# A change to a kernel

A Trainium2 kernel in raw Bass. Each change is traced through the code before it is run; then its result is given, and at the end why.

## The inputs

From the reference program:

~~~python
kernel_name = 'mk_adj_ffn_d2_adj_r2_6a599c'
~~~

The reference program's inputs, by name, type and shape:

~~~text
x: float32 [128, 128, 128]
adj: int32 [128, 128, 128]
L0_gnn_W: float32 [128, 128]
L0_gnn_a_1: float32 [128, 1]
L0_gnn_a_2: float32 [128, 1]
L0_gnn_a_12: float32 [128, 128]
L0_gnn_W_1: float32 [128, 128]
L0_gnn_W_2: float32 [128, 128]
L0_ffn_gate_w: float32 [128, 8]
L0_ffn_gate_b: float32 [8]
L0_ffn_w1: float32 [8, 128, 512]
L0_ffn_b1: float32 [8, 512]
L0_ffn_w2: float32 [8, 512, 128]
L0_ffn_b2: float32 [8, 128]
L1_gnn_W: float32 [128, 128]
L1_gnn_a: float32 [2, 128]
L1_gnn_bias: float32 [128]
L1_ffn_W_gat: float32 [128, 16]
L1_ffn_att_src: float32 [4, 4]
L1_ffn_att_dst: float32 [4, 4]
L1_ffn_b_gat: float32 [16]
L1_ffn_ln_gamma: float32 [16]
L1_ffn_ln_beta: float32 [16]
L1_ffn_W1: float32 [4, 128, 256]
L1_ffn_b1: float32 [4, 256]
L1_ffn_W2: float32 [4, 256, 128]
L1_ffn_b2: float32 [4, 128]
L1_ffn_edge_index: int32 [2, 524288]
~~~

## The kernel

This version passes the check below. Parts that the changes do not touch are left out, as marked.

~~~python
import math
from contextlib import ExitStack
import concourse.bass as bass
from concourse import mybir
ALU = mybir.AluOpType
ACT = mybir.ActivationFunctionType
F32 = mybir.dt.float32
BF16 = mybir.dt.bfloat16
I32 = mybir.dt.int32
U32 = mybir.dt.uint32
AX_X = mybir.AxisListType.X
P = 128
GRAPHS = NODES = FEAT = 128
PER = 4
GROUPS = GRAPHS // PER
WIDE = PER * FEAT
EPS = 1e-5
SLOPE = 0.2
TOKENS = GRAPHS * NODES
EXPERTS = 8
# ... lines 21 to 33 left out
FAN = 64
SEARCHES = 2 * NODES
HEADS = 4
TOP_EXPERTS = 4
GAT = HEADS * TOP_EXPERTS
ROW = GAT + HEADS
TAB = ROW + HEADS
WINDOW = 40
# ... lines 42 to 45 left out
UNIT = 4
UNITS = GRAPHS // UNIT
MATES = 2
PAIRS = UNIT // MATES
# ... lines 50 to 53 left out
SLOT = FEAT + 2
# ... lines 55 to 63 left out
def across(ap, n):
    return bass.AP(ap.tensor, 0, [[0, P], [1, n]])
def live(n, total=GROUPS):
    return not isinstance(n, int) or 0 <= n < total
def normalise(act, out, x, rstd, shift, g):
    for u in range(PER):
        b = g * PER + u
        last = act.activation(out[:, u, :], x[:, bass.ds(b, 1), :].rearrange("p o f -> p (o f)"), ACT.Identity,
                              bias=shift[:, bass.ds(b, 1)], scale=rstd[:, bass.ds(b, 1)])
# ... lines 73 to 76 left out
        last = dve.bn_stats(stats[:, bass.ds(q, 1), :].rearrange("p o s -> p (o s)"), x[:, bass.ds(q, 1), :].rearrange("p o f -> p (o f)"))
    return last
class Norm:
    def __init__(self, sem, tag, stats, scratch, rstd, shift, before=None):
# ... lines 81 to 86 left out
        self.stats, self.scratch, self.rstd, self.shift = stats, scratch, rstd, shift
    def dve_before_root(self, dve):
# ... lines 89 to 96 left out
        dve.scalar_tensor_tensor(s[:, 2, :], s[:, 0, :], 1.0 / FEAT, s[:, 1, :], ALU.mult, ALU.add).then_inc(self.made, 1)
# ... lines 98 to 102 left out
    def dve_behind_root(self, dve):
        s, t = self.scratch, self.stats
        dve.wait_ge(self.rooted, self.turn + 1)
        dve.reciprocal(self.rstd[:, :], s[:, 1, :]).then_inc(self.made, 1)
        dve.tensor_tensor(s[:, 0, :], t[:, :, 1], t[:, :, 4], ALU.add).then_inc(self.made, 1)
        dve.wait_ge(self.made, self.steps + 7)
        dve.scalar_tensor_tensor(self.shift[:, :], s[:, 0, :], -0.5, self.rstd[:, :], ALU.mult, ALU.mult).then_inc(self.done, 1)
class Attention:
    def __init__(self, sem, layer, x, masked, stats, rstd, shift, ident, w, view, small, banks, masked_s, key_made):
        def s(name):
            return sem(f"g{layer}_{name}")
        self.first = layer == 0
        self.x, self.masked, self.stats, self.rstd, self.shift, self.ident, self.w = x, masked, stats, rstd, shift, ident, w
# ... lines 116 to 129 stand in the diff
        self.scored, self.low_s, self.score_s, self.below_s, self.exped, self.probs_turned, self.probsT_s, self.out_s = map(
            s, ("scored", "low", "score", "below", "exped", "probs_turned", "probsT", "out"))
        self.shared, self.held, self.under_s, self.grown_s, self.elu, self.updated, self.stats_s = map(
            s, ("shared", "held", "under", "grown", "elu", "updated", "stats"))
        self.masked_s = masked_s
    def act_step(self, act, n, u):
            m, b, a, f = n - 1, n + 2, n + 3, n + 4
            if live(n):
                act.wait_ge(self.probs_turned, n + 1)
                ge(act, self.out_s, n)
                act.activation(self.probsT[:, :, :], self.b_probsT[:, :, :], ACT.Copy).then_inc(self.probsT_s, 1)
            if live(b):
                act.wait_ge(self.scored, b + 1)
                ge(act, self.score_s, b)
                act.activation(self.low[:, :, :], self.b_score[:, :, :], ACT.Copy, scale=SLOPE).then_inc(self.low_s, 1)
            if live(m) and self.first:
                act.wait_ge(self.held, m + 1)
                act.activation(self.under[:, :, :], self.out[:, :, :], ACT.Relu, scale=-1.0).then_inc(self.under_s, 1)
# ... lines 148 to 154 stand in the diff
                act.activation(self.featT[:, (u + 3) % 2, :, :], self.b_featT[:, :, :], ACT.Copy).then_inc(self.featT_s, 1)
            if live(m) and self.first:
                act.wait_ge(self.under_s, m + 1)
                ge(act, self.updated, m)
                act.activation(self.grown[:, :, :], self.under[:, :, :], ACT.Exp, scale=-1.0).then_inc(self.grown_s, 1)
            if live(f):
                ge(act, self.turned, f - 1)
                normalise(act, self.feat[:, (u + 4) % 2, :, :], self.x, self.rstd, self.shift, f).then_inc(self.normed, 1)
            if live(b):
                act.wait_ge(self.below_s, b + 1)
                ge(act, self.probs_turned, b - 1)
                for v in range(PER):
                    last = act.activation(self.probs[:, (u + 2) % 2, v, :], self.score[:, (u + 2) % 2, v, :], ACT.Exp,
                                          bias=self.below[:, (u + 2) % 2, v:v + 1])
                last.then_inc(self.exped, 1)
            if live(a) and self.first:
                act.wait_ge(self.asked, a + 1)
                ge(act, self.scored, a - 1)
                act.activation(self.queries[:, (u + 3) % 2, :, :], self.b_queries[:, :, :], ACT.Identity, bias=self.w["key_side"]).then_inc(self.queries_s, 1)
    def pe_step(self, pe, n, u, first=None, middle=None):
            w = self.w
            b, a = n + 2, n + 3
            if live(n):
# ... lines 178 to 181 left out
                for v in range(PER):
                    last = pe.transpose(self.b_probsT[:, v, :], self.probs[:, u % 2, v, :], self.ident)
                last.then_inc(self.probs_turned, 1)
            if live(b):
                f = self.featT[:, (u + 2) % 2, :, :]
                ge(pe, self.score_s, b)
                if self.first:
                    pe.wait_ge(self.masked_s, b + 1)
                pe.matmul(self.b_score[:, :, :], w["fill"], self.masked[:, bass.ds(b * PER, PER), :], start=True, stop=False)
                if self.first:
                    pe.wait_ge(self.queries_s, b + 1)
                else:
                    pe.wait_ge(self.featT_s, b + 1)
                    pe.matmul(self.b_score[:, :, :], w["key_side"], f, start=False, stop=False)
                for v in range(PER):
                    if self.first:
                        pe.matmul(self.b_score[:, v, :], self.queries[:, (u + 2) % 2, v, :], f[:, v, :], start=False, stop=False)
                    last = pe.matmul(self.b_score[:, v, :], f[:, v, :], w["query_side"], start=False, stop=(v == PER - 1))
                last.then_inc(self.scored, 1)
            if live(a):
# ... lines 202 to 205 left out
                for v in range(PER):
                    last = pe.transpose(self.b_featT[:, v, :], self.feat[:, (u + 3) % 2, v, :], self.ident)
                last.then_inc(self.turned, 1)
            if live(n):
                pe.wait_ge(self.probsT_s, n + 1)
# ... lines 211 to 218 stand in the diff
            if live(a):
                f = self.featT[:, (u + 3) % 2, :, :]
                pe.wait_ge(self.featT_s, a + 1)
                if self.first:
                    ge(pe, self.queries_s, a)
                    pe.matmul(self.b_queries[:, :, :], w["bilinear"], f, start=True, stop=True).then_inc(self.asked, 1)
                ge(pe, self.right_s, a)
                for v in range(PER):
                    last = pe.matmul(self.b_right[:, v, :, :], f[:, v, :], w["other"], start=True, stop=True)
                last.then_inc(self.righted, 1)
    def dve_held(self, dve, m):
# ... lines 230 to 244 stand in the diff
            return
        dve.wait_ge(self.low_s, b + 1)
        ge(dve, self.exped, b - 1)
        dve.tensor_tensor(self.score[:, b % 2, :, :], self.b_score[:, :, :], self.low[:, :, :], ALU.max).then_inc(self.score_s, 1)
        dve.wait_ge(self.score_s, b + 1)
        dve.tensor_reduce(self.below[:, b % 2, :], self.score[:, b % 2, :, :], AX_X, ALU.max, negate=True).then_inc(self.below_s, 1)
    def dve_biased(self, dve, a):
        if not live(a):
# ... lines 253 to 259 stand in the diff
            return
        mine = self.x[:, m * PER:(m + 1) * PER, :]
        if self.first:
            dve.wait_ge(self.grown_s, m + 1)
            dve.scalar_tensor_tensor(self.out[:, :, :], self.grown[:, :, :], -1.0, self.out[:, :, :], ALU.add, ALU.max).then_inc(self.elu, 1)
# ... lines 265 to 268 left out
class Gate:
    def __init__(self, sem, x, norms, chunk, ident, weight, bias, feat, featT, b_featT, b_out, into):
        self.normed, self.turned, self.featT_s, self.projected, self.kept = (
            sem(f"gate_{n}") for n in ("normed", "turned", "featT", "projected", "kept"))
        self.x, self.norms, self.chunk, self.ident, self.weight, self.bias, self.into = x, norms, chunk, ident, weight, bias, into
        self.feat, self.featT, self.b_featT, self.b_out = feat, featT, b_featT, b_out
    def act_normalise(self, act, g, rstd, shift):
        act.wait_ge(self.norms[g // self.chunk].done, self.norms[g // self.chunk].turn + 1)
        ge(act, self.turned, g - 1)
        normalise(act, self.feat[:, g % 2, :, :], self.x, rstd, shift, g).then_inc(self.normed, 1)
    def pe_turn(self, pe, g):
        pe.wait_ge(self.normed, g + 1)
        ge(pe, self.featT_s, g)
        for v in range(PER):
            last = pe.transpose(self.b_featT[:, v, :], self.feat[:, g % 2, v, :], self.ident)
        last.then_inc(self.turned, 1)
    def act_copy(self, act, g):
        act.wait_ge(self.turned, g + 1)
        ge(act, self.projected, g)
        act.activation(self.featT[:, :, :], self.b_featT[:, :, :], ACT.Copy).then_inc(self.featT_s, 1)
# ... lines 289 to 294 left out
    def dve_keep(self, dve, g):
        dve.wait_ge(self.projected, g + 1)
        at = g % self.chunk * PER
        dve.tensor_tensor(self.into[:, at:at + PER, :], self.b_out[:, :, :], self.bias.unsqueeze(1).to_broadcast([P, PER, EXPERTS]),
                          ALU.add).then_inc(self.kept, 1)
class Projection:
    def __init__(self, sem, tag, x, rstd, shift, ident, weight, cols, into, view, banks, lo=0, turned_in=(0, 1), put_in=(2, 3)):
        self.feat, self.featT = view(lo, 2, PER, FEAT), view(lo + 1024, 2, PER, NODES)
        self.b_featT, self.b_out = ([banks[:, k, :].rearrange("p (v i) -> p v i", v=PER) for k in pair] for pair in (turned_in, put_in))
        self.ahead = len(set(turned_in))
        self.normed, self.turned, self.featT_s, self.projected, self.kept = (
            sem(f"{tag}_{n}") for n in ("normed", "turned", "featT", "projected", "kept"))
        self.x, self.rstd, self.shift, self.ident, self.weight, self.cols, self.into = x, rstd, shift, ident, weight, cols, into
    def act_step(self, act, n, u):
            a, f = n + 1, n + 2
            if live(a):
                act.wait_ge(self.turned, a + 1)
                ge(act, self.projected, a - 1)
                act.activation(self.featT[:, (u + 1) % 2, :, :], self.b_featT[(u + 1) % 2][:, :, :], ACT.Copy).then_inc(self.featT_s, 1)
            if live(f):
                ge(act, self.turned, f - 1)
                normalise(act, self.feat[:, u % 2, :, :], self.x, self.rstd, self.shift, f).then_inc(self.normed, 1)
    def pe_step(self, pe, n, u):
            a = n + 1
            if live(a):
                pe.wait_ge(self.normed, a + 1)
                ge(pe, self.featT_s, a - self.ahead + 1)
                for v in range(PER):
                    last = pe.transpose(self.b_featT[(u + 1) % 2][:, v, :], self.feat[:, (u + 1) % 2, v, :], self.ident)
                last.then_inc(self.turned, 1)
            if live(n):
                pe.wait_ge(self.featT_s, n + 1)
                ge(pe, self.kept, n - self.ahead + 1)
                for v in range(PER):
                    last = pe.matmul(self.b_out[u % 2][:, v, 0:self.cols], self.featT[:, u % 2, v, :], self.weight, start=True, stop=True)
                last.then_inc(self.projected, 1)
    def dve(self, dve, n):
        dve.wait_ge(self.projected, n + 1)
        dve.tensor_scalar(self.into[:, n * PER:(n + 1) * PER, :], self.b_out[n % 2][:, :, 0:self.cols], 1.0, None, ALU.mult).then_inc(self.kept, 1)
def front(nc, sem, a, x, stats, scratch, rstd, shift, masked, tab, W, fills, ident, ones, upto, row_id, wanted, counted, found,
          keys_dram, slots_dram, rows_dram, edges_dram, ids_dram, table_dram):
    with ExitStack() as ctx:
        def sb(name, shape, dt=F32):
            return ctx.enter_context(nc.sbuf_tensor(name, shape, dt))
# ... lines 339 to 343 left out
        row_ids, counts, coarse = sb("row_ids", [P, SEARCHES], U32), sb("counts", [P, SEARCHES]), sb("coarse", [P, FAN])
# ... lines 345 to 347 left out
        att_small = sb("att_small", [P, 16])
        gate_w, gate_b = sb("gate_w", [P, EXPERTS]), sb("gate_b", [P, EXPERTS])
        gat_w, att, att_part = sb("gat_w", [P, TAB]), sb("att", [P, 2, GAT]), sb("att_part", [P, 2, GAT])
        b1, b2 = sb("b1", [P, 2, HC]), sb("b2", [1, 2, FEAT])
        banks = ctx.enter_context(nc.psum_tensor("banks", [P, 8, 512], F32))
        def view(lo, *shape):
            flat = arena[:, lo:lo + math.prod(shape)]
            names = "abcde"[:len(shape)]
            return flat.rearrange(f"p ({' '.join(names)}) -> p {' '.join(names)}", **dict(zip(names, shape)))
        edges_in, x_in, gate_in, gat_in, gat_made, key_made, shifted_ids, part_taken = (
            sem(n) for n in ("edges_in", "x_in", "gate_in", "gat_in", "gat_made", "key_made", "shifted_ids", "part_taken"))
        zeroed, slots_clear, cleared, masked_s = (sem(n) for n in ("zeroed", "slots_clear", "cleared", "masked"))
        adj_in = [sem(f"adj_in{c}") for c in range(ADJ_SLOTS)]
        made, half_ready, turned, copied, sorted_s, keys_out, ids_s, ids_out = (
            sem(f"sort_{n}") for n in ("step", "half_ready", "turned", "copied", "sorted", "keys_out", "ids", "ids_out"))
        norms = [Norm(sem, "gnn0", stats, scratch, rstd, shift)]
# ... lines 364 to 373 stand in the diff
        PROJECTED = {12 + g + g // GATED: g for g in range(GROUPS)}
        LAST_OF = [12 + (c + 1) * GATED - 1 + c for c in range(CHUNKS)]
        x0_norms = []
        for c in range(CHUNKS):
            cols = slice(c * ROWS, (c + 1) * ROWS)
            x0_norms.append(Norm(sem, "x0", stats[:, cols, :], scratch[:, :, cols], rstd[:, cols], shift[:, cols], x0_norms[-1] if c else None))
# ... lines 380 to 384 left out
        sent_feat = view(10792, 2, PER, SLOT)
        logits, resets = view(11832, ROWS, EXPERTS), view(12088, EXPERTS, ROWS + 1)
# ... lines 387 to 389 left out
        grown, work = of(row_ids[:, :].bitcast(F32), 0, ROWS, EXPERTS), of(counts[:, :], 0, ROWS, EXPERTS)
        ahead = of(spare, 1536, EXPERTS, ROWS + 1)
        b_place = banks[:, 1, 128:128 + ROWS * EXPERTS].rearrange("p (e n) -> p e n", e=EXPERTS)
        gate = Gate(sem, x, x0_norms, GATED, ident, gate_w[:, :], gate_b[:, :], of(spare, 0, 2, PER, FEAT), of(spare, 1024, PER, NODES),
                    banks[:, 4, :].rearrange("p (v i) -> p v i", v=PER), banks[:, 1, 0:PER * EXPERTS].rearrange("p (v e) -> p v e", v=PER), logits)
# ... lines 395 to 401 stand in the diff
            gat_norms.append(Norm(sem, "gat", stats[:, cols, :], scratch[:, :, cols], rstd[:, cols], shift[:, cols], gat_norms[-1] if c else None))
        gnn1_norms = []
        for c in range(GROUPS // CHUNK):
            cols = slice(c * CHUNK * PER, (c + 1) * CHUNK * PER)
            gnn1_norms.append(Norm(sem, "gnn1", stats[:, cols, :], scratch[:, :, cols], rstd[:, cols], shift[:, cols], gnn1_norms[-1] if c else None))
# ... lines 407 to 410 left out
        w1, w2 = view(0, 2, HIDDEN), view(1024, 2, HC, FEAT)
        RING = 5
        rows = [view(7168 + k * PER * SLOT, PER, SLOT) for k in range(RING)]
        rowsT, hid, res = view(9768, 2, WIDE), view(2048, 2, HC, WIDE), view(6144, 2, PER, FEAT)
        b_rowsT = banks[:, 0, :].rearrange("p (r i) -> p r i", r=PER)
        b_hid, b_res = banks[:, 1:4, :], banks[:, 4:6, :].rearrange("p u (r i) -> p u r i", r=PER)
        w_in, res_out = ((sem(f"x0_{n}_even"), sem(f"x0_{n}_odd")) for n in ("w", "out"))
        rows_in = [sem(f"x0_rows{k}") for k in range(RING)]
        rows_turned, rowsT_s, hid_mm, hid_s, res_mm, res_s = (sem(f"x0_{n}") for n in ("turned", "rowsT", "hid_mm", "hid", "res_mm", "res"))
# ... lines 420 to 426 stand in the diff
            free = from_to["sorted"][1]
            def part_of(lo, *shape):
                names = "abcd"[:len(shape)]
                return free[:, lo:lo + math.prod(shape)].rearrange(f"p ({' '.join(names)}) -> p {' '.join(names)}", **dict(zip(names, shape)))
# ... lines 431 to 433 left out
            return (hot_node, hot_graph, part_of(lo, 3 * P), part_of(lo + 3 * P, 3 * P).bitcast(I32), part_of(lo + 6 * P, 2, FAN),
                    part_of(lo + 7 * P, 2, FAN).bitcast(I32))
        held, whole, below = (adjacent[:, c, 0:2 * P].bitcast(F32) for c in range(3))
        held_v = held.rearrange("p (q m) -> p q m", m=MATES)
# ... lines 438 to 444 stand in the diff
        HALVED = 4
        THERE_AFTER = {0: -1, 1: 3, 2: 9, 3: 15, 4: 22, 5: 29, 6: 35}
        BACK_AFTER = {0: -1, 1: 3, 2: 9, 3: 15, 4: 23, 5: 30, 6: 36}
        from_to = {}
        block = ctx.enter_context(nc.Block())
        REPEAT = 16
        key, spread_a, spread_b = (view(k * COLS, COLS).bitcast(I32) for k in range(3))
        KEY_PARTS = ((spread_a, 2 * MATES * NODES * (UNITS - 1) << LOG_NODES), (spread_b, 2 * NODES << 6),
# ... lines 453 to 455 left out
        def clear(sp, table, done):
            flat = table.rearrange("(p r) d -> p (r d)", p=P)
            width = math.gcd(flat.shape[1], CLEAR)
            for c in range(clears(table)):
                part = flat[:, c * CLEAR * REPEAT:min((c + 1) * CLEAR * REPEAT, flat.shape[1])].rearrange("p (r w) -> p r w", w=width)
                sp.dma_start(part, zeros[:, 0:width].unsqueeze(1).to_broadcast(list(part.shape))).then_inc(done, 16)
        @block.vector
        def _(dve):
# ... lines 464 to 469 left out
            def link(ins):
                step(ins)
                join()
# ... lines 473 to 484 left out
            def sort():
# ... lines 486 to 497 left out
                for k in range(LOG_COLS, LOG_EDGES + 1):
                    if k > LOG_COLS:
                        for h in (0, 1):
                            cols = slice(h * HALF, (h + 1) * HALF)
# ... lines 502 to 519 left out
                    for h in (0, 1):
                        cols = slice(h * HALF, (h + 1) * HALF)
# ... lines 522 to 548 left out
            dve.wait_ge(edges_in, 32)
            source, target = ping[:, :].bitcast(I32), pong[:, :].bitcast(I32)
            link(dve.tensor_scalar(key, target, 2 * NODES - 1, LOG_NODES + 1, ALU.bitwise_and, ALU.logical_shift_left))
            for c, (part, mask) in enumerate(KEY_PARTS):
                dve.wait_ge(shifted_ids, c + 1)
# ... lines 554 to 559 stand in the diff
            dve.tensor_reduce(gat_w[:, GAT:TAB], att_part[:, :, :].rearrange("p a (h e) -> p (a h) e", h=HEADS), AX_X, ALU.add).then_inc(gat_made, 1)
            dve.wait_ge(x_in, 16)
            for g in range(GROUPS):
                bn(dve, stats, x, g).then_inc(first_stats, 1)
            dve.wait_ge(first_stats, GROUPS)
# ... lines 565 to 572 left out
            def wide(ap):
                return ap.unsqueeze(2).to_broadcast([P, ROWS, EXPERTS])
            def choose(c):
# ... lines 576 to 579 left out
                link2(dve.scalar_tensor_tensor(L, work[:, :, :], 0.0, order[:, :].unsqueeze(1).to_broadcast([P, ROWS, EXPERTS]), ALU.is_equal, ALU.mult))
# ... lines 581 to 587 left out
            def place(c):
                cols = slice(c * ROWS, (c + 1) * ROWS)
                dve.wait_ge(exped, c + 1)
                link2(dve.tensor_reduce(prob[:, :], grown[:, :, :], AX_X, ALU.add))
                link2(dve.reciprocal(prob[:, :], prob[:, :]))
# ... lines 593 to 606 left out
            for n in range(-2, LAST_OF[-1] + 3):
# ... lines 608 to 617 left out
                att0.dve_held(dve, n - 1)
                att0.dve_scores(dve, n + 2)
# ... lines 620 to 623 left out
                att0.dve_updated(dve, n - 1)
                if n >= GATED and n % GATED == 0 and n <= GROUPS:
                    dve.wait_ge(att0.stats_s, n)
# ... lines 627 to 629 left out
            def combine(n):
                dve.wait_ge(came[n % 2], 16 * (n // 2 + 1))
                mine = x[:, n * PER:(n + 1) * PER, :]
                dve.tensor_tensor(mine, mine, got[:, n % 2, :, :], ALU.add).then_inc(added, 1)
                dve.wait_ge(added, n + 1)
                bn(dve, stats, x, n).then_inc(got_stats, 1)
            for _ in sorter:
                pass
            joined = 0
            dve.sem_inc(sorted_s, 1)
            table, tiles = from_to["sorted"]
            hot_node, hot_graph, span, span_i, part, part_i = rank_views()
            tiles_u = tiles[:, :].bitcast(U32)
            link(dve.tensor_copy(coarse[:, :], table[:, 0:COLS:FAN]))
            step(dve.tensor_scalar(part_i[:, 0, :], coarse[:, :].bitcast(I32), LOG_NODES, MATES - 1, ALU.logical_shift_right, ALU.bitwise_and))
            step(dve.tensor_scalar(part_i[:, 1, :], coarse[:, :].bitcast(I32), LOG_NODES + 7, 8 * NODES - MATES, ALU.logical_shift_right, ALU.bitwise_and))
            join()
            link(dve.tensor_tensor(part_i[:, 1, :], part_i[:, 1, :], part_i[:, 0, :], ALU.bitwise_or))
            link(dve.tensor_scalar(part_i[:, 0, :], coarse[:, :].bitcast(I32), LOG_NODES + 1, NODES - 1, ALU.logical_shift_right, ALU.bitwise_and))
# ... lines 649 to 651 left out
            for c in range(FAN // BATCH):
                ge(dve, counted_s, c - 1)
                cols = slice(c * BATCH, (c + 1) * BATCH)
                dve.tensor_tensor(hot_node[:, c % 2, :, :], span[:, 0:P].unsqueeze(1).to_broadcast([P, BATCH, P]),
                                  part[:, 0, cols].unsqueeze(2).to_broadcast([P, BATCH, P]), ALU.is_equal).then_inc(hot, 1)
                dve.tensor_tensor(hot_graph[:, c % 2, :, :], span[:, P:3 * P].unsqueeze(1).to_broadcast([P, BATCH, 2 * P]),
# ... lines 658 to 663 stand in the diff
            rows_f = found[:, 1, :]
            below_0, below_1 = below[:, 0:P], below[:, P:2 * P]
            link(dve.tensor_copy(whole[:, 0:P], b_whole))
            link(dve.tensor_tensor_scan(below_0, ones[:, 0:1].to_broadcast([P, P]), whole[:, 0:P], 0.0, ALU.mult, ALU.add))
            link(dve.tensor_tensor(below_0, below_0, whole[:, 0:P], ALU.subtract))
# ... lines 669 to 678 left out
            def search():
                n = searched[0]
                searched[0] += 1
                cols = slice(n * SEARCH, (n + 1) * SEARCH)
                dve.wait_ge(fetched_s[n % FETCHED], 16 * SEARCH * (n // FETCHED + 1))
                dve.tensor_tensor(before[:, :, :], fetched[:, n % FETCHED, :, :],
                                  wanted[:, cols].unsqueeze(2).to_broadcast([P, SEARCH, FAN]), ALU.is_lt).then_inc(compared, 1)
# ... lines 686 to 688 left out
            for n in range(-3, GROUPS + 1):
                att1.dve_held(dve, n - 1)
                att1.dve_scores(dve, n + 2)
                att1.dve_biased(dve, n + 3)
                att1.dve_updated(dve, n - 1)
# ... lines 694 to 702 left out
                if n >= CHUNK and n % CHUNK == 0:
                    dve.wait_ge(att1.stats_s, n)
# ... lines 705 to 707 left out
                if n >= LAG:
                    gat.dve(dve, n - LAG)
# ... lines 710 to 720 left out
            for n in range(GROUPS + 1 - LAG, GROUPS):
                gat.dve(dve, n)
                if n % 4 == 3 and searched[0] < SEARCHES // SEARCH:
                    search()
            while searched[0] < SEARCHES // SEARCH:
                search()
            dve.scalar_tensor_tensor(found[:, 0, :], rows_f, float(FAN), counts[:, :], ALU.mult, ALU.add)
        @block.sync
        def _(sp):
            sp.dma_start(ping[:, :].bitcast(I32), a["edges"][0, :].rearrange("(p f) -> p f", p=P)).then_inc(edges_in, 16)
            sp.dma_start(pong[:, :].bitcast(I32), a["edges"][1, :].rearrange("(p f) -> p f", p=P)).then_inc(edges_in, 16)
            sp.dma_start(gat_w[:, 0:GAT], a["gat_w"]).then_inc(gat_in, 16)
# ... lines 733 to 735 left out
            sp.dma_start(gate_b[:, :], across(a["gate_b"], EXPERTS)).then_inc(gate_in, 16)
            for c in range(GROUPS):
                ge(sp, masked_s, c - ADJ_SLOTS + 1)
# ... lines 739 to 752 left out
            for n in range(GROUPS):
                ge(sp, added, n - 1)
                sp.dma_start(got[:, n % 2, :, :], tokens_v[:, n * PER:(n + 1) * PER, :]).then_inc(came[n % 2], 16)
# ... lines 756 to 762 left out
            table_v = table_dram.rearrange("(b i) c -> i b c", i=NODES)
            for c in range(GROUPS // CHUNK):
                cols = slice(c * CHUNK * PER, (c + 1) * CHUNK * PER)
                sp.wait_ge(gat.kept, (c + 1) * CHUNK)
                sp.dma_start(table_v[:, cols, :], tab[:, cols, :]).then_inc(tabled, 16)
            sp.wait_ge(tabled, 16 * (GROUPS // CHUNK))
        @block.tensor
        def _(pe):
            def there_or_back(n):
                pe.wait_ge(half_ready, n + 1)
                for k in range(4):
                    ge(pe, copied, 4 * n + k - 1)
                    for v in range(PER):
                        blk = n % 2 * BLOCKS // 2 + k * PER + v
                        last = pe.transpose(banks[:, 6 + k % 2, v * P:(v + 1) * P], from_to[n][0][:, blk * P:(blk + 1) * P], ident)
# ... lines 778 to 782 left out
            for n in range(-3, LAST_OF[-1] + 2):
# ... lines 784 to 791 left out
                att0.pe_step(pe, n, n % 4, first, middle)
# ... lines 793 to 797 left out
                if n - 1 in LAST_OF:
# ... lines 799 to 801 left out
                    pe.matmul(b_place[:, :, :], ones[:, :], ahead[:, :, 0:ROWS], start=False, stop=True).then_inc(ranked, 1)
            def turn_rows(m):
                pe.wait_ge(rows_in[m % RING], 16 * (m // RING + 1))
                ge(pe, rowsT_s, m)
                for r in range(PER):
                    last = pe.transpose(b_rowsT[:, r, :], rows[m % RING][:, r, 0:FEAT], ident)
# ... lines 808 to 816 left out
            def results(n):
# ... lines 818 to 820 left out
                pe.matmul(b_res[:, n % 2, :, :], ones[0:1, :], b2[:, e % 2, :].unsqueeze(1).to_broadcast([1, PER, FEAT]), start=True, stop=False)
# ... lines 822 to 845 left out
            for c in range(FAN):
                pe.wait_ge(hot, c // BATCH * 2 + 2)
                last = pe.matmul(b_held, hot_node[:, c // BATCH % 2, c % BATCH, :], hot_graph[:, c // BATCH % 2, c % BATCH, :],
                                 start=(c == 0), stop=(c == FAN - 1))
# ... lines 850 to 852 left out
            for to, by in ((b_upto, upto), (b_whole, ones)):
# ... lines 854 to 857 left out
            for n in range(-3, GROUPS + LAG):
                att1.pe_step(pe, n, n % 4)
                gat.pe_step(pe, n - LAG, n % 4)
        @block.scalar
        def _(act):
            def there_or_back(n):
                for k in range(4):
                    at = n % 2 * HALF + k * 512
                    act.wait_ge(turned, 4 * n + k + 1)
                    act.activation(from_to[n][1][:, at:at + 512], banks[:, 6 + k % 2, :], ACT.Copy).then_inc(copied, 1)
# ... lines 868 to 871 left out
            for c, (column, shift_by, bias) in enumerate(((pong, LOG_NODES, 0), (pong, 6, 0), (pong, 16, 0), (ping, LOG_NODES, NODE_BIT))):
                ge(act, part_taken, c - 1)
                act.activation(KEY_PARTS[c][0], column[:, :].bitcast(I32), ACT.Copy, bias=float(bias << shift_by),
# ... lines 875 to 877 left out
            def send_rows(g):
                if g >= 2:
                    act.wait_ge(sent[g % 2], 16 * PER * (g // 2))
                normalise(act, sent_feat[:, g % 2, :, 0:FEAT], x, rstd, shift, g)
                if g % GATED == 0:
                    act.wait_ge(routed, g // GATED + 1)
                act.activation(sent_feat[:, g % 2, :, FEAT:SLOT], mark[:, g * PER:(g + 1) * PER, :], ACT.Copy).then_inc(sent_normed, 1)
            act.wait_ge(masked_s, GROUPS)
            for n in range(-4, LAST_OF[-1] + 3):
                if n in PROJECTED:
                    gate.act_copy(act, PROJECTED[n])
                att0.act_step(act, n, n % 4)
# ... lines 890 to 893 left out
                for c in range(CHUNKS):
                    if n == LAST_OF[c] + 1:
                        act.wait_ge(less, c + 1)
                        act.activation(grown[:, :, :], work[:, :, :], ACT.Exp).then_inc(exped, 1)
# ... lines 898 to 901 left out
            def copy_rows(m):
                act.wait_ge(rows_turned, m + 1)
                ge(act, hid_mm, (m - 1) * HC)
                act.activation(rowsT[:, m % 2, :], b_rowsT[:, :, :].rearrange("p r i -> p (r i)"), ACT.Copy).then_inc(rowsT_s, 1)
                if m >= 4:
                    act.wait_ge(res_out[m % 2], 16 * PER * ((m - 4) // 2 + 1))
                act.activation(token_of[:, m % 4, :].unsqueeze(2), rows[m % RING][:, :, FEAT:FEAT + 1], ACT.Copy, bias=float(NO_TOKEN), scale=-1.0).then_inc(token_s, 1)
            def grow(n):
# ... lines 910 to 912 left out
                for c in range(HC):
                    at = n * HC + c
                    act.wait_ge(hid_mm, at + 1)
                    act.activation(hid[:, n % 2, c, :], b_hid[:, at % 3, :], ACT.Relu, bias=b1[:, e % 2, c:c + 1]).then_inc(hid_s, 1)
# ... lines 917 to 952 left out
        def _(pool):
            pool.memset(zeros[:, :], 0.0).then_inc(zeroed, 1)
            flat = masked[:, :, :].rearrange("p b j -> p (b j)")
            for c in range(GROUPS):
                pool.wait_ge(adj_in[c % ADJ_SLOTS], 16 * (c // ADJ_SLOTS + 1))
                pool.tensor_scalar(flat[:, c * WIDE:(c + 1) * WIDE], adjacent[:, c % ADJ_SLOTS, :], 0, None, ALU.is_le).then_inc(masked_s, 1)
            pool.iota(order_i[:, :], [[-1, EXPERTS]], base=EXPERTS, channel_multiplier=0).then_inc(ordered, 1)
            pool.iota(mark_i[:, :], [[-NODES, GRAPHS]], base=NO_TOKEN, channel_multiplier=-1).then_inc(ordered, 1)
# ... lines 961 to 965 left out
            def load(e):
# ... lines 967 to 969 left out
                pool.dma_start(b2[:, h, :], bass.AP(a["b2"].tensor, e * FEAT, [[0, 1], [1, FEAT]])).then_inc(w_in[h], 16)
            pool.wait_ge(slots_clear, clears(slots_dram) * 16)
            for n in range(GROUPS):
                if n == GROUPS - GATED:
                    pool.wait_ge(att0.out_s, GROUPS)
# ... lines 975 to 994 left out
            for n in range(SEARCHES // SEARCH):
                ge(pool, looked, n - FETCHED + 1)
                for c in range(SEARCH):
                    q = n * SEARCH + c
                    pool.indirect_dma_start(fetched[:, n % FETCHED, c, :], None, keys_dram,
                                            bass.IndirectOffsetOnAxis(row_ids[:, q:q + 1], 0)).then_inc(fetched_s[n % FETCHED], 16)
def edges_and_experts1(nc, sem, a, x, rstd, shift, node, found, counted, source_ids, row_id, table_dram, edges_dram, out, ident, ones):
    E = TOP_EXPERTS
    SPAN = UNIT * NODES
    ROOT_GUESS = float(0x5F3759DF)
    with ExitStack() as ctx:
        def sb(name, shape, dt=F32):
            return ctx.enter_context(nc.sbuf_tensor(name, shape, dt))
        def ps(name, shape):
            return ctx.enter_context(nc.psum_tensor(name, shape, F32))
# ... lines 1010 to 1026 left out
        msg, got, sums, adv = sb("win_msg", [P, UNIT, WINDOW, GAT]), sb("win_got", [P, UNIT, GAT]), sb("win_sums", [P, UNIT, HEADS]), sb("win_adv", [P, PAIRS])
# ... lines 1028 to 1037 left out
        b_next, b_featT, b_hid, b_res = ps("b_next", [P, 512]), ps("x1_b_featT", [P, UNIT, P]), ps("x1_b_hid", [P, 2, SPAN]), ps("x1_b_res", [P, E, UNIT, FEAT])
# ... lines 1039 to 1065 left out
        def _(dve):
            made = [0]
            def link(ins, mark=None):
                ins.then_inc(prepared, 1)
                made[0] += 1
                dve.wait_ge(prepared, made[0])
                marks[mark] = made[0]
# ... lines 1073 to 1172 left out
            def turn(came, unit, theirs, after):
# ... lines 1174 to 1247 left out
                FACES = [P, UNIT, E, E]
                other, own = s4[:, :, :].unsqueeze(2).to_broadcast(FACES), s4[:, :, :].unsqueeze(3).to_broadcast(FACES)
                step(dve.tensor_tensor(equals[:, :, :, :], other, own, ALU.is_equal))
                step(dve.tensor_tensor(ahead[:, :, :, :], other, own, ALU.is_gt))
# ... lines 1252 to 1254 left out
                then(dve.tensor_tensor(equals[:, :, :, :], equals[:, :, :, :], earlier[:, :, :].unsqueeze(1).to_broadcast(FACES), ALU.mult))
# ... lines 1256 to 1260 left out
                then(dve.reciprocal(first[:, :], first[:, :]))
# ... lines 1262 to 1288 left out
        def _(pool):
            pool.affine_select(out=column_end[:, :], in_=ones[:, :], compare_op=ALU.is_ge, fill=0.0, base=-(P - 1),
# ... lines 1291 to 1293 left out
            pool.affine_select(out=beside[:, :], in_=beside[:, :], compare_op=ALU.not_equal, fill=1.0, base=-1,
                               pattern=[[-1, P]], channel_multiplier=1).then_inc(drawn, 1)
            pool.affine_select(out=corner[:, :], in_=column_end[:, :], compare_op=ALU.is_ge, fill=0.0, base=0,
# ... lines 1297 to 1331 left out
        def _(sp):
            for u in (0, 1):
                sp.dma_start(ids[:, u, :], ids_v[u]).then_inc(ids_in[u], 16)
            sp.dma_start(last_node[:, :], bass.AP(table_dram.tensor, (TOKENS - 1) * TAB, [[0, P], [1, TAB]])).then_inc(consts_in, 16)
            for to, of in ((gat_b, "gat_b"), (gamma, "gamma"), (beta, "beta")):
                sp.dma_start(to[:, :], across(a[of], GAT)).then_inc(consts_in, 16)
# ... lines 1338 to 1353 left out
        def _(act):
            for to, of in ((w1[:, :, :], a["w1b"]), (b1[:, :], a["b1b"]), (w2[:, :, :], a["w2b"]),
                           (b2[:, :, :].rearrange("p e d -> p (e d)"), across(a["b2b"], E * FEAT))):
# ... lines 1357 to 1364 left out
            def turn(mine, before):
                for v in range(UNIT):
                    b = mine * UNIT + v
                    last = act.activation(feat[:, v, :], x[:, bass.ds(b, 1), :].rearrange("p o f -> p (o f)"), ACT.Identity,
                                          bias=shift[:, bass.ds(b, 1)], scale=rstd[:, bass.ds(b, 1)])
                last.then_inc(normed, 1)
                take(act, turned, 1)
                act.activation(featT[:, :], b_featT[:, :, :].rearrange("p v i -> p (v i)"), ACT.Copy).then_inc(featT_s, 1)
                take(act, hid_free, 1)
                for c in range(E * HC1):
                    act.wait_ge(hid_mm, c + 1)
                    act.activation(hid[:, c, :], b_hid[:, c % 2, :], ACT.Gelu, bias=b1[:, c:c + 1]).then_inc(hid_s, 1)
# ... lines 1377 to 1392 left out
        def _(pe):
# ... lines 1394 to 1400 left out
            pe.transpose(b_most, most[:, :].to_broadcast([P, P]), ident).then_inc(shifted, 1)
            pe.wait_ge(prepared, marks["due"])
            pe.matmul(b_due, ones[:, :], due[:, :], start=True, stop=True).then_inc(spread, 1)
            pe.wait_ge(prepared, marks["plan"])
            for c in range(4):
                last = pe.transpose(b_plan[:, c, :], plan_f[:, c:c + 1].to_broadcast([P, P]), ident)
            last.then_inc(turned_plan, 1)
            pe.wait_ge(weights_in, 64)
            def turn():
                take(pe, normed, 1)
                for v in range(UNIT):
                    last = pe.transpose(b_featT[:, v, :], feat[:, v, :], ident)
# ... lines 1413 to 1420 left out
                for e in range(E):
                    pe.matmul(b_res[:, e, :, :], ones[0:1, :], b2[0:1, e, :].unsqueeze(1).to_broadcast([1, UNIT, FEAT]), start=True, stop=False)
# ... lines 1423 to 1433 left out
def build(nc, a, out):
    keys_dram = nc.dram_tensor("keys", (EDGES // FAN, FAN), F32).ap()
    slots_dram = nc.dram_tensor("slots", (EXPERTS * CAPACITY, SLOT), F32).ap()
    rows_dram = nc.dram_tensor("token_results", (TOKENS, FEAT), F32).ap()
    table_dram = nc.dram_tensor("node_table", (TOKENS, TAB), F32).ap()
    ids_dram = nc.dram_tensor("edge_sources", (P + 4 * PART // COLS, COLS), U32).ap()
    edges_dram = nc.dram_tensor("edge_table", (BLOCKS_MAX * BLOCK, ROW), F32).ap()
    with ExitStack() as top:
# ... lines 1442 to 1450 left out
        def keep(name, shape, dt=F32):
            return top.enter_context(nc.sbuf_tensor(name, shape, dt))
        x = keep("x", [P, GRAPHS, FEAT])
        stats = keep("stats", [P, GRAPHS, 6])
        rstd = keep("rstd", [P, GRAPHS])
        shift = keep("shift", [P, GRAPHS])
        scratch = keep("scratch", [P, 3, P])
        ident = keep("ident", [P, P])
        ones = keep("ones", [P, P])
# ... lines 1460 to 1464 left out
        fills = keep("fills", [P, 2, P], BF16)
        W = {n: keep(n, [P, k]) for n, k in (("bilinear", P), ("key_col", 1), ("query_row0", P), ("both0", 2 * P),
                                             ("query_row1", P), ("key_row1", P), ("other1", P), ("bias1", P))}
        with ExitStack() as ctx:
            def sb(name, shape, dt=F32):
                return ctx.enter_context(nc.sbuf_tensor(name, shape, dt))
            w0T, a12, cols0, w1, cols1 = sb("w0T", [P, P]), sb("a12", [P, P]), sb("cols0", [P, 2]), sb("w1g", [P, P]), sb("cols1", [P, 2])
            m1 = sb("m1", [P, P])
            vec = sb("vec", [P, 4])
            ps = ctx.enter_context(nc.psum_tensor("setup_ps", [P, 2, 512], F32))
            loaded, drawn, prod, made, keyed = sem("loaded"), sem("drawn"), sem("setup_product"), sem("setup_step"), sem("setup_keyed")
            block = ctx.enter_context(nc.Block())
# ... lines 1477 to 1483 stand in the diff
                pool.memset(ident[:, :], 0.0).then_inc(drawn, 1)
                pool.memset(ones[:, :], 1.0).then_inc(drawn, 1)
                pool.iota(row_id[:, :], [[0, 1]], base=0, channel_multiplier=1).then_inc(drawn, 1)
                for c in range(2 * MATES):
                    pool.iota(wanted[:, c * ALL_PAIRS:(c + 1) * ALL_PAIRS].bitcast(I32), [[MATES * NODES, ALL_PAIRS]], base=c // 2,
                              channel_multiplier=MATES).then_inc(drawn, 1)
                pool.wait_ge(drawn, 7)
                pool.affine_select(out=ident[:, :], in_=ident[:, :], compare_op=ALU.not_equal, fill=1.0, base=0,
                                   pattern=[[-1, P]], channel_multiplier=1).then_inc(drawn, 1)
                pool.affine_select(out=upto[:, :], in_=ones[:, :], compare_op=ALU.is_ge, fill=0.0, base=0,
# ... lines 1494 to 1504 left out
            def _(dve):
# ... lines 1506 to 1514 left out
                dve.tensor_copy(W["key_col"][:, :], vec[:, 0:1])
                dve.tensor_copy(W["query_row0"][:, :], vec[:, 1:2].to_broadcast([P, P]))
                dve.tensor_copy(W["query_row1"][:, :], vec[:, 2:3].to_broadcast([P, P]))
                dve.tensor_copy(W["key_row1"][:, :], vec[:, 3:4].to_broadcast([P, P]))
                dve.wait_ge(drawn, 8)
                for layer, fill in enumerate((-9e15, -1e12)):
                    dve.tensor_scalar(fills[:, layer, :], ident[:, :], fill / SLOPE, None, ALU.mult)
                dve.wait_ge(prod, 4)
                dve.tensor_copy(W["bilinear"][:, :], ps[:, 1, 0:P])
        masked = keep("masked", [P, GRAPHS, NODES], BF16)
        tab = masked[:, :, :].rearrange("p b j -> p (b j)").bitcast(F32)[:, 0:GRAPHS * TAB].rearrange("p (n c) -> p n c", c=TAB)
        front(nc, sem, a, x, stats, scratch, rstd, shift, masked, tab, W, fills, ident[:, :], ones, upto, row_id[:, :], wanted, counted[:, :], found,
              keys_dram, slots_dram, rows_dram, edges_dram, ids_dram, table_dram)
        renew_semaphores()
        edges_and_experts1(nc, sem, a, x, rstd, shift, tab, found, counted[:, :], ids_dram, row_id[:, :], table_dram, edges_dram, out, ident[:, :], ones)
_OUTS = [((GRAPHS, NODES, FEAT), "float32")]
def kernel(**inputs):
# ... lines 1532 to 1537 left out
    laid = {
# ... lines 1539 to 1544 left out
        "gnn0_w1": i["L0_gnn_W_1"],
        "gnn0_w2": i["L0_gnn_W_2"],
        "gnn1_w": i["L1_gnn_W"],
        "gnn1_wT": i["L1_gnn_W"].T,
        "gnn1_aT": i["L1_gnn_a"].T,
        "gnn1_bias": i["L1_gnn_bias"],
# ... lines 1551 to 1554 left out
        "w2": i["L0_ffn_w2"].reshape(EXPERTS, hc, P, FEAT).transpose(0, 2, 1, 3),
        "b2": i["L0_ffn_b2"],
        "gat_w": i["L1_ffn_W_gat"],
# ... lines 1558 to 1563 left out
        "w2b": i["L1_ffn_W2"].reshape(TOP_EXPERTS, hc1, P, FEAT).transpose(2, 0, 1, 3).reshape(P, -1, FEAT),
# ... lines 1565 to 1573 left out
    out = nc.dram_tensor("out_dram", (NODES, GRAPHS, FEAT), _mybir.dt.from_np(_np.dtype(dtype)), kind="ExternalOutput").ap()
# ... lines 1575 to 1577 left out
~~~

## The check

Each version is built for the chip and then run in the instruction-level simulator with its race detector on. The run must end, and the outputs must be finite and agree with the reference within bounds. A version can fail by a data race, a semaphore race, a deadlock, NaN or inf, wrong values, a read of memory that it has not written, or a refusal by the build. The simulator fills memory that was never written with NaN and refuses most reads of bytes that still belong to an earlier tile.

## Change 1, to the kernel above

~~~diff
--- before.py
+++ after.py
@@ -116,14 +116,17 @@
         self.sides = 2 if self.first else 1
         self.feat, self.featT = view(0, 2, PER, FEAT), view(1024, 2, PER, NODES)
         self.deep = 3 if self.first else 4
-        self.right = view(2048, self.deep, PER, self.sides, FEAT)
-        self.queries = view(5120, 2, PER, NODES)
-        self.low, self.score = view(6144, PER, NODES), view(6656, 2, PER, NODES)
-        self.probs, self.probsT = view(7680, 2, PER, NODES), view(8704, PER, NODES)
-        self.out, self.under, self.grown = view(9216, PER, FEAT), view(9728, PER, FEAT), view(10240, PER, FEAT)
+        self.columns = self.sides * FEAT + 1
+        self.right = view(2048, self.deep, PER, self.columns)
+        self.near = slice((self.sides - 1) * FEAT, self.columns)
+        self.queries = view(5136, 2, PER, NODES)
+        self.low, self.score = view(6160, PER, NODES), view(6672, 2, PER, NODES)
+        self.probs, self.probsT = view(7696, 2, PER, NODES), view(8720, PER, NODES)
+        self.out, self.under, self.grown = view(9232, PER, FEAT), view(9744, PER, FEAT), view(10256, PER, FEAT)
         self.below, self.share = small[:, 0:2 * PER].rearrange("p (u v) -> p u v", u=2), small[:, 2 * PER:3 * PER]
-        self.b_featT, self.b_queries, self.b_probsT, self.b_score, self.b_near, self.b_sum = (
-            banks[:, k, :].rearrange("p (v i) -> p v i", v=PER) for k in (0, 0, 4, 5, 6, 7))
+        self.b_featT, self.b_queries, self.b_probsT, self.b_score = (
+            banks[:, k, :].rearrange("p (v i) -> p v i", v=PER) for k in (0, 0, 4, 5))
+        self.b_near = banks[:, 6:8, :].rearrange("p b (w i) -> p (b w) i", w=2)
         self.b_right = banks[:, 2:2 + self.sides, :].rearrange("p b i -> p (b i)").rearrange("p (v s i) -> p v s i", v=PER, s=self.sides)
         self.normed, self.turned, self.featT_s, self.asked, self.queries_s, self.righted, self.right_s = map(
             s, ("normed", "turned", "featT", "asked", "queries", "righted", "right"))
@@ -148,7 +151,7 @@
             if live(b) and self.first:
                 act.wait_ge(self.righted, b + 1)
                 ge(act, self.held, b - 2)
-                act.activation(self.right[:, b % self.deep, :, :, :], self.b_right[:, :, :, :], ACT.Copy).then_inc(self.right_s, 1)
+                act.activation(self.right[:, b % self.deep, :, 0:2 * FEAT], self.b_right.rearrange("p v s i -> p v (s i)"), ACT.Copy).then_inc(self.right_s, 1)
             if live(a):
                 act.wait_ge(self.turned, a + 1)
                 ge(act, self.scored, a - 1)
@@ -211,8 +214,7 @@
                 pe.wait_ge(self.right_s, n + 1)
                 ge(pe, self.held if self.first else self.updated, n)
                 for v in range(PER):
-                    pe.matmul(self.b_sum[:, 0, v:v + 1], self.probsT[:, v, :], w["ones"], start=True, stop=True)
-                    last = pe.matmul(self.b_near[:, v, :], self.probsT[:, v, :], self.right[:, n % self.deep, v, 0, :], start=True, stop=True)
+                    last = pe.matmul(self.b_near[:, v, 0:FEAT + 1], self.probsT[:, v, :], self.right[:, n % self.deep, v, self.near], start=True, stop=True)
                 last.then_inc(self.out_s, 1)
             if middle:
                 middle()
@@ -230,15 +232,15 @@
         if not live(m):
             return
         dve.wait_ge(self.out_s, m + 1)
-        dve.reciprocal(self.share[:, :], self.b_sum[:, 0, 0:PER]).then_inc(self.shared, 1)
+        dve.reciprocal(self.share[:, :].unsqueeze(2), self.b_near[:, :, FEAT:FEAT + 1]).then_inc(self.shared, 1)
         dve.wait_ge(self.shared, m + 1)
         for v in range(PER):
             if self.first:
-                last = dve.scalar_tensor_tensor(self.out[:, v, :], self.b_near[:, v, :], self.share[:, v:v + 1], self.right[:, m % self.deep, v, 1, :],
+                last = dve.scalar_tensor_tensor(self.out[:, v, :], self.b_near[:, v, 0:FEAT], self.share[:, v:v + 1], self.right[:, m % self.deep, v, 0:FEAT],
                                                 ALU.mult, ALU.add)
             else:
                 q = self.x[:, m * PER + v, :]
-                last = dve.scalar_tensor_tensor(q, self.b_near[:, v, :], self.share[:, v:v + 1], q, ALU.mult, ALU.add)
+                last = dve.scalar_tensor_tensor(q, self.b_near[:, v, 0:FEAT], self.share[:, v:v + 1], q, ALU.mult, ALU.add)
         last.then_inc(self.held if self.first else self.updated, 1)
     def dve_scores(self, dve, b):
         if not live(b):
@@ -253,7 +255,7 @@
             return
         dve.wait_ge(self.righted, a + 1)
         ge(dve, self.out_s, a - 3)
-        dve.tensor_tensor(self.right[:, a % 4, :, 0, :], self.b_right[:, :, 0, :],
+        dve.tensor_tensor(self.right[:, a % 4, :, 0:FEAT], self.b_right[:, :, 0, :],
                           self.w["bias"].unsqueeze(1).to_broadcast([P, PER, FEAT]), ALU.add).then_inc(self.right_s, 1)
     def dve_updated(self, dve, m):
         if not live(m):
@@ -364,10 +366,10 @@
         first_stats = sem("first_stats")
         att0 = Attention(sem, 0, x, masked, stats, rstd, shift, ident,
                          {"bilinear": W["bilinear"][:, :], "key_side": W["key_col"][:, :], "query_side": W["query_row0"][:, :],
-                          "other": W["both0"][:, :], "fill": fills[:, 0, :], "ones": ones[:, 0:1]}, view, att_small, banks, masked_s, key_made)
+                          "other": W["both0"][:, :], "fill": fills[:, 0, :]}, view, att_small, banks, masked_s, key_made)
         att1 = Attention(sem, 1, x, masked, stats, rstd, shift, ident,
                          {"key_side": W["key_row1"][:, :], "query_side": W["query_row1"][:, :],
-                          "bias": W["bias1"][:, :], "other": W["other1"][:, :], "fill": fills[:, 1, :], "ones": ones[:, 0:1]},
+                          "bias": W["bias1"][:, :], "other": W["other1"][:, :], "fill": fills[:, 1, :]},
                          view, att_small, banks, masked_s, key_made)
         GATED = 8
         CHUNKS, ROWS = GROUPS // GATED, GATED * PER
@@ -395,7 +397,7 @@
         route, less, exped, chosen_s, ranked, placed, ordered, routed = (sem(f"route_{n}") for n in (
             "step", "less", "exp", "chosen", "ranked", "placed", "order", "done"))
         LAG, CHUNK = 12, GROUPS // 4
-        gat = Projection(sem, "gat", x, rstd, shift, ident, gat_w[:, :], TAB, tab, view, banks, 4096, (1, 1), (3, 3))
+        gat = Projection(sem, "gat", x, rstd, shift, ident, gat_w[:, :], TAB, tab, view, banks, 4112, (1, 1), (3, 3))
         gat_norms = []
         for c in range(GROUPS // CHUNK):
             cols = slice(c * CHUNK * PER, (c + 1) * CHUNK * PER)
@@ -420,7 +422,7 @@
         slots_v = slots_dram.rearrange("(k p r) d -> k p r d", p=P, r=PER)
         tokens_v = rows_dram.rearrange("(b i) d -> i b d", i=NODES)
         token_s, marked, unwritten = sem("x0_token"), sem("marked"), sem("unwritten")
-        got = view(9216, 2, PER, FEAT)
+        got = view(9232, 2, PER, FEAT)
         came, added, got_stats = (sem("got_even"), sem("got_odd")), sem("got_added"), sem("got_stats")
         BATCH, SEARCH, FETCHED = 8, 8, 4
         def rank_views():
@@ -438,7 +440,7 @@
         b_held, b_upto, b_whole = banks[:, 0, 0:2 * P], banks[:, 1, 0:P], banks[:, 2, 0:P]
         span_s, rank, hot, counted_s, summed, ranked_s = (sem(f"rank_{n}") for n in ("span", "step", "hot", "counted", "summed", "done"))
         flat_adj = adjacent[:, :, :].rearrange("p c f -> p (c f)").bitcast(F32)
-        fetched = view(10240, FETCHED, SEARCH, FAN)
+        fetched = view(10256, FETCHED, SEARCH, FAN)
         before = flat_adj[:, 0:SEARCH * FAN].rearrange("p (c f) -> p c f", c=SEARCH)
         fetched_s, compared, looked = [sem(f"fetched{u}") for u in range(FETCHED)], sem("compared"), sem("looked")
         HALF, LEVELS, BLOCKS = COLS // 2, LOG_EDGES - LOG_COLS, COLS // P
@@ -554,6 +556,7 @@
                 link(dve.scalar_tensor_tensor(key, part, mask, key, ALU.bitwise_and, ALU.bitwise_or))
                 dve.sem_inc(part_taken, 1)
             link(dve.scalar_tensor_tensor(source, source, NODE_BIT - 1, key, ALU.bitwise_and, ALU.bitwise_or))
+            link(dve.memset(att0.right[:, :, :, 2 * FEAT:2 * FEAT + 1], 1.0))
             dve.wait_ge(gat_in, 32)
             dve.tensor_tensor(att_part[:, :, :], att[:, :, :], gat_w[:, 0:GAT].unsqueeze(1).to_broadcast([P, 2, GAT]), ALU.mult).then_inc(gat_made, 1)
             dve.wait_ge(gat_made, 1)
@@ -658,6 +661,7 @@
                                   part[:, 1, cols].unsqueeze(2).to_broadcast([P, BATCH, 2 * P]), ALU.is_equal).then_inc(hot, 1)
                 combine(joined)
                 joined += 1
+            link(dve.memset(att1.right[:, :, :, FEAT:FEAT + 1], 1.0))
             dve.wait_ge(counted_s, FAN // BATCH)
             dve.tensor_copy(held[:, :], b_held).then_inc(rank, 1)
             dve.wait_ge(summed, 2)
@@ -1477,7 +1481,7 @@
             @block.sync
             def _(sp):
                 for to, of in ((w0T, a["gnn0_wT"]), (a12, a["gnn0_a12"]), (cols0, a["gnn0_a"]), (w1, a["gnn1_w"]), (cols1, a["gnn1_aT"]),
-                               (W["both0"][:, 0:P], a["gnn0_w2"]), (W["both0"][:, P:2 * P], a["gnn0_w1"]), (W["other1"], a["gnn1_wT"]), (W["bias1"], across(a["gnn1_bias"], P))):
+                               (W["both0"][:, 0:P], a["gnn0_w1"]), (W["both0"][:, P:2 * P], a["gnn0_w2"]), (W["other1"], a["gnn1_wT"]), (W["bias1"], across(a["gnn1_bias"], P))):
                     sp.dma_start(to[:, :], of).then_inc(loaded, 16)
             @block.gpsimd
             def _(pool):
~~~

### Trace

1. The hunks, in order.
- `Attention.__init__`: `right` becomes [P, deep, PER, columns] with one extra column. `queries`, `low`, `score`, `probs`, `probsT`, `out`, `under` and `grown` move up 16 elements. `b_sum` goes, and `b_near` spans banks 6 and 7.
- `act_step`: the layer 0 copy writes columns 0:256.
- `pe_step`: the sum matmul goes, and the near matmul yields 129 columns.
- `dve_held`: the reciprocal reads column 128, and the near and self slices change.
- `dve_biased`: writes 0:FEAT.
- The `"ones"` keys leave both weight dictionaries.
- `gat` moves to 4112, `got` to 9232, `fetched` to 10256.
- Two DVE memsets write the ones columns.
- The halves of `both0` swap.

2. Layout, layer 0. `columns` = 2·128+1 = 257, so `right` takes 3·4·257 = 3084 elements, 2048..5132. `queries` begins at 5136 and ends at 6160. `low` is 6160..6672, `score` 6672..7696, `probs` 7696..8720, `probsT` 8720..9232, `out` 9232..9744, `under` ..10256, `grown` ..10768. `sent_feat` starts at 10792, so a `send_rows` that overlaps the tail of att0 stays clear. Lines 380 to 384 and 387 to 389 are left out, and a small view at 10752..10768 cannot be excluded there.

3. Layout, layer 1. `columns` = 129, and 4·4·129 = 2064 gives 2048..4112. `gat` has `feat` 4112..5136 and `featT` 5136..6160, where `low` starts. `queries` lies under `featT`, but its writer and reader are both guarded by `self.first`. `got` is 9232..10256, starting where `probsT` ends. `fetched` is 4·8·64 = 2048 elements, 10256..12304. Does the arena reach that far? `resets` is `view(12088, EXPERTS, ROWS + 1)`, which ends at 12088+264 = 12352, so it does. `resets` belongs to routing, earlier than the searches.

4. PSUM shape. `banks[:, 6:8, :]` split by w=2 has strides 512 and 256, which merge to [P, 4, 256]. v=0 is bank 6 columns 0..128, v=1 bank 6 256..384, v=2 and v=3 the same in bank 7. No output crosses a bank. Each matmul is `start=True, stop=True`. The `first_mm` of v=1 clears the bits of v=0 but not its data (the Trainium skill, PSUM), and nothing accumulates there afterwards, so the values stand.

5. Sharing banks 6 and 7 with the sort. `there_or_back` transposes into `banks[:, 6 + k % 2, ...]`, k = 0..3, and ACT copies them out. Could a transpose now land in bank 7 over near values that DVE has not read? k=0 writes bank 6, which held all of `b_near` before, so overwriting it already required the latest `held`. k=1 in bank 7 follows on the same PE stream, after that wait. Conversely, could near of bank 6 or 7 overwrite an uncopied transpose? The old first matmul wrote `b_sum` in bank 7, the bank of k=3, the last copy. A wait that covers it also covers k=2 in bank 6, as ACT is strict FIFO and `copied` is incremented by the copies in turn. Lines carrying these waits are left out, but the requirement is no stronger than before. `b_right` uses 2:4, `gat` banks 1 and 3, `b_probsT` 4, `b_score` 5: no new neighbour.

6. PE against DVE on `b_near`. `ge(pe, self.held if self.first else self.updated, n)` stands before the matmuls. `out_s` is on v=3's matmul, and matmuls complete in order. DVE waits `out_s >= m+1`, so the reciprocal on both banks sees finished data. The reciprocal's operands are [P,4,1] on each side: `share.unsqueeze(2)` and `b_near[:, :, 128:129]`. A single PSUM tensor input per instruction holds for the scalar_tensor_tensor as well.

7. Values. `b_right` is (v s i), and side s is the s-th half of `both0`. Side 0 is now `gnn0_w1`, side 1 `gnn0_w2`. `near` = slice(128, 257) takes side 1 (w2) plus the ones column; the added term is 0:FEAT (w1). Before, near took side 0 = w2 and the addend side 1 = w1, the same pairing. Layer 1: `near` = slice(0, 129). The ones column gives sum over j of probsT[j, i], the same as the removed matmul. The copy's input "p v (s i)" is [P,4,256] with strides 256 and 1, matching its output.

8. Slot reuse of `right`. Layer 0: the write of group b waits `held >= b-2`, so group b-3 in the same slot of three is finished. For b=3 that is held ≥ 1. Layer 1: `out_s >= a-3` frees a-4 in four slots; a=4 needs 1. The ones column is touched by neither write.

9. att0's ones column. The memset covers places in 2304..5132, under `key` and `spread_a`. COLS: four steps of four blocks per half gives BLOCKS = 32 and COLS = 4096, so `key` is 0..4096 and `spread_a` 4096..8192. Are they dead? The DVE loop waits `shifted_ids >= c+1` for every c before taking each part, so all ACT writes are complete. The last read of `key` is the `link` on `source`, which joins before the memset. Does a later ACT shift remain? The ACT loop has four columns, all awaited.

10. Does PE see it? The memset is itself inside `link`, whose `join()` waits for it. DVE then issues the statistics and norm, whose `done` gates ACT's `normalise`, then `normed`, `turned`, `featT_s`, `righted`, `right_s`, and PE waits `right_s >= n+1`. The exact norm wait in ACT lies in left-out lines, but `rstd` and `shift` come from DVE and need it. The order holds.

11. att1's ones column, places in 2176..4112, lies under `hid` (2048..6144, as `res` starts at 6144). Could PE still be reading `hid`, or ACT writing it? The memset follows `combine(joined)` inside the rank phase, and `combine` waits `came`, a load of `tokens_v` from `rows_dram`. Every expert row is scattered there by token index, so even the first load must follow all scatters. Those follow the result copies, which follow the PE matmuls that read `hid`, which follow ACT's writes of it. The SP waits at 739 to 752 are left out, though a race-free load demands them. The memset is therefore after the last `hid` access.

12. Who overwrites those columns afterwards? `w1` and `w2` end at 2048, `got` and `fetched` are above 9232, and the rank views lie in `from_to["sorted"][1]` and `adjacent`. `dve_biased` writes 0:128 only. The memset's `link` precedes the `rank` increment on `held`, and counted PE work then leads on to the PE att1 loop; att1's own `dve_biased` increments `right_s` later on DVE after the joined memset. Ordered.

13. Added `link` calls and counts. Each raises the step semaphore by one and waits for it on DVE itself. Does another engine wait for an absolute value of it? The printed PE waits use `half_ready`, `hot`, `copied` and others, and ACT uses `turned`, `shifted_ids`' partner `part_taken` and others; none is raised by the memsets. The definition of `step` is left out. No wait or increment went with the removed sum matmul, since `out_s` was on the near matmul.

14. Remaining uses of removed names: `b_sum` and `w["ones"]` occur in no printed line after the change. The memset APs [P,3,4,1] and [P,4,4,1] are fp32 SBUF. The 129-column moving operand is below 512.

15. The riskiest new access is the memset of `att1.right` under `hid`. `dve.wait_ge(came[n % 2], ...)` in `combine` closes it, and for att0 the `link` after the `shifted_ids` waits does the same. The sum now read from banks 6 and 7 is gated by `out_s`. No printed line leads to a fault; what is left is risk in unseen views and waits. The forecast is a pass.

Verdict before the run: it passes the check (chance of passing: 86 in 100).

### Result

The version passed the check. It also gave the right result on a Trainium2 chip.

## Why change 1 passed

A near version deadlocked:

~~~text
DeadlockException: Deadlock detected!
simulate(): machine quiescent with 48 timeline(s) still parked — deadlock:
  core 0 I-11413: parked on SemWait { wait: SyncWait { sync_type: semaphore, id: 201, ant_name: Some("norm_step_gnn1"), wait_mode: sem_ge_imm, wait_value: Some(5), wait_reg: None }, receive_overhead_ns: 8 }
  core 0 I-13411: parked on SemWait { wait: SyncWait { sync_type: semaphore, id: 235, ant_name: Some("rank_done"), wait_mode: sem_ge_imm, wait_value: Some(1), wait_reg: None }, receive_overhead_ns: 8 }
[cut]
~~~

From that version to this one:

~~~diff
--- before.py
+++ after.py
@@ -641,6 +641,4 @@
             joined = 0
             dve.sem_inc(sorted_s, 1)
-            dve.wait_ge(added, 1)
-            link(dve.memset(att1.right[:, :, :, FEAT:FEAT + 1], 1.0))
             table, tiles = from_to["sorted"]
             hot_node, hot_graph, span, span_i, part, part_i = rank_views()
@@ -664,4 +662,5 @@
                 combine(joined)
                 joined += 1
+            link(dve.memset(att1.right[:, :, :, FEAT:FEAT + 1], 1.0))
             dve.wait_ge(counted_s, FAN // BATCH)
             dve.tensor_copy(held[:, :], b_held).then_inc(rank, 1)
~~~

The riskiest new access is the memset of `att1.right[:, :, :, FEAT:FEAT + 1]`. Its places, 2176 to 4111, lie under `hid` (2048 to 6143), which the first expert layer uses. It must therefore come after the last use of `hid`. In this version it follows eight calls of `combine(joined)`, and each begins with `dve.wait_ge(came[n % 2], ...)`. That load of token results should follow every scatter, though the SP waits before it are left out.

The near version put the memset before the rank loop, behind `dve.wait_ge(added, 1)`. The only printed increment of `added` is `.then_inc(added, 1)` inside `combine`, which the Vector engine itself issues later in the same stream. With `joined = 0` just set, no `combine` had run. The engine therefore waits on its own later instruction.

The printed message shows waits on `rank_done` at 1 and `norm_step_gnn1` at 5, and the rest is cut. They are likely downstream of the stalled Vector stream, since the rank loop and the gnn1 norms come after it. The wait on `added` is not in the printed part. The rule comes from the code: a wait must not precede, on its own engine, the only increment that can meet it.

The trace in hindsight. The forecast was right. Step 11 decided it: the memset lies after `combine`, whose `came` wait orders it behind `hid`. One slip was found, and it is harmless: step 7 says that the copy's input, with strides 256 and 1, matches its output, but the output steps 257 elements per `v`, so only the shape [P,4,256] matches. The recounts hold: 3·4·257 = 3084, ending at 5132; 4·4·129 = 2064, ending at 4112; `fetched` ends at 12304, below 12352. Steps 2, 5, 10 and 11 rested partly on left-out lines: small views near 10752, the waits that cover the last sort copies, ACT's norm wait, and the SP waits before the token load. Step 13 left the definition of `step` open. The pass settles these doubts for the simulator, and the chip run gave the right result. The trace did not ask whether a wait on `added` could have served instead.

To carry over. When a one-time write into reused memory is placed behind a semaphore wait, find which engine increments that semaphore. If it is the waiting engine itself, the increment must stand earlier in its stream, and the wait it rests on must follow the old buffer's last use.
